# A change to a kernel

A Trainium2 kernel in raw Bass. Each change is traced through the code before it is run; then its result is given, and at the end why.

## The inputs

From the reference program:

~~~python
kernel_name = 'mk_conv_preact_d4_conv_nhwc256_r4_734199'
~~~

The reference program's inputs, by name, type and shape:

~~~text
x: float32 [8, 32, 32, 64]
L0_conv_wg: float32 [3, 3, 64]
L0_conv_wg1: float32 [3, 3, 64]
L0_conv_g_gamma: float32 [64]
L0_conv_g_beta: float32 [64]
L0_conv_g_mean: float32 [64]
L0_conv_g_var: float32 [64]
L0_conv_g1_gamma: float32 [64]
L0_conv_g1_beta: float32 [64]
L0_conv_g1_mean: float32 [64]
L0_conv_g1_var: float32 [64]
L0_conv_out_gamma: float32 [64]
L0_conv_out_beta: float32 [64]
L0_conv_out_mean: float32 [64]
L0_conv_out_var: float32 [64]
L1_conv_kernel: float32 [3, 3, 64, 64]
L1_conv_bias: float32 [64]
L2_conv_ln_g: float32 [64]
L2_conv_ln_b: float32 [64]
L2_conv_in_proj_w: float32 [256, 64]
L2_conv_conv_w: float32 [128, 4]
L2_conv_conv_b: float32 [128]
L2_conv_x_proj_w: float32 [36, 128]
L2_conv_dt_proj_w: float32 [128, 4]
L2_conv_dt_proj_b: float32 [128]
L2_conv_A_log: float32 [128, 16]
L2_conv_D: float32 [128]
L2_conv_out_proj_w: float32 [64, 128]
L2_conv_proj_w: float32 [64, 64]
L2_conv_proj_b: float32 [64]
L2_conv_skip_scale: float32 [1]
~~~

## The kernel

This version passes the check below. Parts that the changes do not touch are left out, as marked.

~~~python
import concourse.bass as bass
from concourse import mybir
from contextlib import ExitStack
fp32 = mybir.dt.float32
bf16 = mybir.dt.bfloat16
ALU = mybir.AluOpType
ACT = mybir.ActivationFunctionType
AX = mybir.AxisListType
B, H, W, C = 8, 32, 32, 64
PAIRS = B // 2
HALVES = PAIRS // 2
L = H * W
P = 128
BLK = L // P
HB = 16
BANK = 512
D_STATE = 16
# ... lines 18 to 20 left out
FRAME = (H + 2) * (W + 2)
# ... lines 22 to 29 left out
V_ALOG = V_CONVW + 4
NVEC = V_ALOG + D_STATE
MAT = ["ident", "neg_ident", "group_mean", "roll_up", "roll_down", "roll_diff", "dct"]
M = {n: i for i, n in enumerate(MAT)}
def fused_blocks(nc, x, vec, mats, conv_w, in_w, xbc_w, xdt_w, dtp_w, out_w, proj_w, out):
    ctx = ExitStack()
    with ctx:
        def sb(name, cols, dt=fp32, parts=P):
            return ctx.enter_context(nc.sbuf_tensor(name, [parts, cols], dt))
        sems = {}
        def S(name):
            if name not in sems:
                sems[name] = ctx.enter_context(nc.semaphore("s_" + name))
            return sems[name]
        xres = [sb(f"xres{k}", L) for k in range(2)]
        vecs = sb("vecs", NVEC + 32)
# ... lines 46 to 52 stand in the diff
        outw = sb("outw", C)
        projw = sb("projw", P)
        skipI = sb("skipI", P)
        diagD = sb("diagD", P)
        Amat = sb("Amat", D_STATE)
# ... lines 58 to 64 stand in the diff
            return vecs[:, V[name]:V[name] + 1]
        ident = mt("ident")
        PS = [ctx.enter_context(nc.psum_tensor(f"ps{i}", [P, 2 * BANK], fp32)) for i in range(4)]
# ... lines 68 to 74 stand in the diff
        for k in range(2):
            arena = sb(f"arena{k}", arena_cols)
            for parts, table in [(A, stage0), (D, later)]:
                t, at = {}, 0
                for name, cols in table:
                    t[name] = arena[:, at:at + cols]
                    at += cols
                parts.append(t)
            for t, tag, names in [(A[k], "a", [("st", 12), ("ag", 8), ("gn", 4)]),
                                  (D[k], "d", [("st", 12), ("ag", 8), ("gn", 4), ("m", 16), ("v", 16), ("r", 16)])]:
                for name, cols in names:
# ... lines 86 to 93 stand in the diff
        F = [{"X2": D[k]["X2"]} for k in range(2)]
        for name, at in [("SQ", ("DL", 1)), ("XN", ("DU", 0)), ("V1", ("DU", 1)), ("X3", ("XS", 0)),
                         ("T1", ("XS", 1)), ("A2", ("DL", 0)), ("T2", ("DL", 1)), ("OT", ("DU", 0))]:
            F[0][name] = D[0][at[0]][:, at[1] * L:at[1] * L + L]
        for name, at in [("SQ", "W3"), ("XN", "R1"), ("V1", "W2"), ("X3", "W4"), ("T1", "W3"), ("A2", "W2"),
                         ("T2", "R1"), ("OT", "X2")]:
            F[1][name] = D[1][at]
        UU = [D[0]["W4"], D[0]["W5"], D[1]["W4"], D[1]["W5"]]
# ... lines 102 to 111 stand in the diff
        def frm(t):
            return t[:, 0:FRAME].rearrange("p (h w) -> p h w", h=H + 2)
        def wrapped(t):
            return t[:, :].rearrange("p (h w) -> p h w", h=H)
        def blk(t, k):
            return t[:, k * P:(k + 1) * P]
        def half(t, n):
            return t[:, n * BANK:(n + 1) * BANK]
# ... lines 120 to 127 stand in the diff
            return blk(D[n // 4]["END"], n % 4)
        def turned(h, j):
            return 5 * h + [1, 3, 4, 5][j]
        ROWS_TURNED = 2
        def g_count(h, g):
# ... lines 133 to 154 left out
            if g == 3:
                return final_ps(h, k)
            return PS[2] if g == 0 and h > 0 else PS[2 * k + 1]
        def two_images(j, name):
            return D[j // 2][name][:, (j % 2) * L:(j % 2) * L + L]
# ... lines 160 to 166 stand in the diff
                dst = xres[k][:, :].rearrange("p (k b c) -> p b k c", b=2, c=C)[:, b]
                eng.dma_start(dst, x_pix[4 * h + 2 * k + b]).then_inc(S("next_x" if h else f"loaded{k}"), 16)
        out_v = out.rearrange("b l (kb kq) c -> b kq l kb c", kq=4)
        def store_quarter(eng, h, k, kq):
            src = F[k]["OT"][32 * kq:32 * kq + 32, :].rearrange("l (kb b c) -> l kb b c", b=2, c=C)
            for b in range(2):
                eng.dma_start(out_v[4 * h + 2 * k + b][kq], src[:, :, b]).then_inc(S(f"stored{k}"), 16)
        @block.sync
        def _(sp):
            for name in PRIMED:
# ... lines 177 to 199 stand in the diff
                for kq in range(2 if last_tail(h, k) else 4):
# ... lines 201 to 215 stand in the diff
                        plain(sp)
                        load_x(sp, h + 1, k)
                for s in range(4, SCANS):
                    c_row(h, s)
                    if s == SCANS - 3:
                        store_out(h, 0)
                store_out(h, 1)
            for k in range(2):
                sp.wait_ge(S(f"stored{k}"), 128 * HALVES)
        @block.gpsimd
        def _(pool):
# ... lines 227 to 229 left out
            pool.wait_ge(S("setup"), 3)
# ... lines 231 to 237 left out
            def relu_part(h, j):
                pool.wait_ge(S("sp"), 4 * h + j + 1)
                pool.wait_ge(S(f"rx{j // 2}"), 2 * h + j % 2 + 1)
                du = two_images(j, "DU")
                tt(du, du, two_images(j, "DL"), ALU.subtract).then_inc(S("spw"), 1)
            def delta_u(h, j):
                pool.wait_ge(S("delta"), 4 * h + j + 1)
                tt(two_images(j, "DU"), two_images(j, "DL"), two_images(j, "XS"), ALU.mult).then_inc(S("du"), 1)
            def state_times_c(h, s):
                pool.wait_ge(S("scan"), SCANS * h + s + 1)
                pool.wait_ge(S(f"c{s % 4}"), 16 * (D_STATE * h + s // 4 + 1))
                if s >= 2:
                    pool.wait_ge(S("sum"), SCANS * h + s - 1)
                tt(HC[s % 2], HS[s % 2], CB[s % 4], ALU.mult).then_inc(S("hc"), 1)
# ... lines 252 to 303 left out
                    if s == 50:
                        root(D[0], h, 3, 0)
            layer_root(D[1], 4 * HALVES)
            root(D[1], HALVES - 1, 3, 1)
        @block.tensor
# ... lines 309 to 315 stand in the diff
            def transposes(src, dst):
                for n in range(BLK):
                    last = nc.tensor.transpose(blk(dst, n), blk(src, n), ident)
                return last
            def group_mean(t, h, g, k):
                pe.wait_ge(S(f"group{k}"), g_stats(h, g))
                mm(g_ps(h, g, k)[:, 0:2], mt("group_mean"), t["ag"][:, 0:2], start=True, stop=True).then_inc(S(f"gmean{k}"), 1)
            def conv_taps(ps, taps, frame, n, chosen, first=0):
                for tap in chosen:
                    dy, dx = tap // 3, tap % 3
                    last = mm(half(ps, n), taps(tap), frame[:, dy + HB * n:dy + HB * n + HB, dx:dx + W],
                              start=(tap == first), stop=(tap == 8))
                return last
            def project(ps, w, src):
                for n in range(2):
                    last = mm(half(ps, n)[0:w.shape[1], :], w, half(src, n), start=True, stop=True)
                return last
            def x_channels(h, k, ps):
# ... lines 334 to 337 left out
                transposes(xres[k], ps).then_inc(S("a_xT"), 1)
            def depthwise(h, k, w, n):
                pe.wait_ge(S("a_tap"), (OFF_PE - 1) * (4 * h + 2 * k + w + 1))
                for tap in range(OFF_PE, 9):
                    dy, dx = tap // 3, tap % 3
                    last = mm(half(conv_ps(h, k, w), n), blk(diag, 9 * (1 - w) + tap), frm(A[k]["fz"])[:, dy + HB * n:dy + HB * n + HB, dx:dx + W],
                              start=False, stop=(tap == 8), skip_group_check=True)
                if n == 1:
                    last.then_inc(S(f"a_conv{w}"), 1)
            def write_all(ps):
                for n in range(2):
                    last = mm(half(ps, n), sel[:, 0:P], sel[:, 0:BANK], start=True, stop=True, skip_group_check=True)
                last.then_inc(S("a_open"), 1)
            def spin(ps, n):
                for _ in range(n):
                    mm(half(ps, 1), sel[:, 0:P], sel[:, 0:BANK], start=True, stop=True, skip_group_check=True)
            def divergence(h, k):
# ... lines 355 to 358 left out
                g, ps = img(a["g"]), img(PS[2 * k])
                for n in range(2):
                    r = slice(HB * n, HB * n + HB)
                    mm(ps[:, r, :], mt("roll_diff"), img(a["g1"])[:, r, :], start=True, stop=False)
                    mm(ps[:, r, 0:31], ident, g[:, r, 1:32], start=False, stop=False)
                    mm(ps[:, r, 31:32], ident, g[:, r, 0:1], start=False, stop=False)
                    mm(ps[:, r, 1:32], mt("neg_ident"), g[:, r, 0:31], start=False, stop=False)
                    last = mm(ps[:, r, 0:1], mt("neg_ident"), g[:, r, 31:32], start=False, stop=True)
                last.then_inc(S("a_div"), 1)
            def rolls(h, k):
# ... lines 369 to 372 left out
                project(PS[2 * k + 1], mt("roll_down"), a["Pmy"]).then_inc(S("a_rollm"), 1)
                pe.wait_ge(S("a_Py"), 4 * h + 2 * k + 2)
                pe.wait_ge(S("a_Pe"), 2 * h + k + 1)
                project(PS[2 * k], mt("roll_up"), a["R"]).then_inc(S("a_rollp"), 1)
            def conv_part(k, n, chosen):
                return conv_taps(PS[2 * k], lambda tap: blk(convw, tap), frm(D[k]["cfz"]), n, chosen)
# ... lines 379 to 384 left out
            def in_proj(h, k, b):
                d, i = D[k], 2 * h + b
                pe.wait_ge(S("xnc"), 2 * h + k + 1)
                if b == 1:
                    pe.wait_ge(S(f"rx{k}"), i)
                for n in range(2):
# ... lines 391 to 413 stand in the diff
                pe.wait_ge(S("scaled"), len(X_STEPS) * h + i + 1)
                pe.wait_ge(S("scan"), SCANS * h + s - 1)
                transposes(TB[i % 2], PS[s % 2]).then_inc(S("bb"), 1)
            def fill(h, s):
                if s in Z_STEPS:
# ... lines 419 to 421 left out
            def turn_du(h, j):
# ... lines 423 to 426 left out
                transposes(two_images(j, "DU"), PS[2]).then_inc(S("turned"), 1)
            def turn_rows(h):
                pe.wait_ge(S("kept"), turned(h, 0))
                transposes(ROWS, PS[2]).then_inc(S("turned"), 1)
            def sum_of(h, s):
                j, first = s // D_STATE, s % D_STATE == 0
                if first:
                    pe.wait_ge(S("y_read"), ONE + 4 * h + j)
                    plain(pe)
                pe.wait_ge(S("hc"), SCANS * h + s + 1)
                for n in range(2):
                    last = mm(half(PS[3], n), ident, half(HC[s % 2], n), start=first, stop=True, skip_group_check=True)
                last.then_inc(S("sum"), 1)
                if first:
                    for n in range(2):
                        mm(half(PS[3], n), diagD[:, :], half(two_images(j, "XS"), n), start=False, stop=True, skip_group_check=True)
            def skip(k):
                for n in range(BLK):
                    mm(blk(PS[2], n), blk(D[k]["XNC"], n), skipI[:, :], start=(n % 4 == 0), stop=False, skip_group_check=True)
            def out_proj(h, j):
                k, b = j // 2, j % 2
                pe.wait_ge(S("y_read"), ONE + 4 * h + j + 1)
                for n in range(BLK):
                    last = mm(blk(PS[2], n)[:, C * b:C * b + C], blk(D[k]["SZ"], BLK * b + n), outw[:, :],
                              start=False, stop=True, skip_group_check=True)
                if b == 1:
                    last.then_inc(S("mo"), 1)
# ... lines 454 to 456 left out
            def last_proj(h, k):
                pe.wait_ge(S("v1"), 2 * h + k + 1)
                project(PS[2], projw[:, :], F[k]["V1"]).then_inc(S("proj"), 1)
# ... lines 460 to 464 left out
            def first_dct(h, k):
                pe.wait_ge(S("t1"), 2 * h + k + 1)
                for n in range(BLK):
                    last = mm(blk(dct_ps(h, k), n), blk(F[k]["T1"], n), mt("dct"), start=True, stop=True, skip_group_check=True)
                last.then_inc(S("dct1"), 1)
# ... lines 470 to 472 left out
            def keep_x3(h, k):
# ... lines 474 to 477 left out
                for n in range(BLK):
                    mm(blk(final_ps(h, k), n), blk(F[k]["X3"], n), ident, start=(n % 4 == 0), stop=False, skip_group_check=True)
            def second_dct(h, k):
                pe.wait_ge(S("t2"), 2 * h + k + 1)
                for n in range(2):
                    last = mm(half(final_ps(h, k), n), mt("dct"), half(F[k]["T2"], n), start=False, stop=True, skip_group_check=True)
                last.then_inc(S("final"), 1)
# ... lines 485 to 493 left out
            for h in range(HALVES):
# ... lines 495 to 524 left out
                with pe.Fori(0, STEPS) as t:
                    for k in range(2):
# ... lines 527 to 531 left out
                        for n in range(2):
                            last = mm(half(mix, n), ident, half(a["g"], n), start=False, stop=False, skip_group_check=True)
                        last.then_inc(S(f"mix{k}"), 1)
                        for name, count, mname, src in [("c", 2 * it + 1, "roll_up", "Pmy"), ("c", 2 * it + 2, "roll_down", "sden"),
                                                        ("e", it + 1, "ident", "X")]:
                            pe.wait_ge(S(f"a{k}_{name}"), count)
                            for n in range(2):
                                last = mm(half(mix, n), mt(mname), half(a[src], n), start=False, stop=(name == "e"), skip_group_check=True)
                        last.then_inc(S(f"mix{k}"), 1)
# ... lines 541 to 549 left out
                n2_pixels(h, 0)
                conv_part(1, 1, range(9)).then_inc(S("c_conv"), 1)
                spin(PS[1], 8)
                xn_channels(h, 0)
                group_mean(D[1], h, 2, 1)
# ... lines 555 to 580 stand in the diff
                    if s == 2:
                        pe.wait_ge(S("rx1"), 2 * h + 2)
                        turn_du(h, 0)
                    if s == 3:
                        turn_rows(h)
                    if s == 5:
                        pe.wait_ge(S("kept"), 5 * h + ROWS_TURNED)
                        turn_du(h, 1)
                    if s == 23:
                        if h + 1 < HALVES:
                            pe.wait_ge(S("group1"), g_var(h + 1, 0))
                        else:
                            pe.wait_ge(S("kept"), turned(h, 1))
                        turn_du(h, 2)
                    if s == 28:
                        pe.wait_ge(S("kept"), turned(h, 2))
                        turn_du(h, 3)
                    if s == 32:
                        pe.wait_ge(S("kept"), turned(h, 3))
                        skip(0)
                    if h + 1 < HALVES:
                        if s == 7:
                            pe.wait_ge(S("kept"), turned(h, 1))
# ... lines 604 to 656 left out
        def _(act):
            def av(out_, in_, func, scale=1.0, bias=0.0, accum_out=None):
                return nc.scalar.activation(out_, in_, func, bias=bias, scale=scale, accum_out=accum_out)
# ... lines 660 to 663 left out
            av(dtw[:, :], PS[3][:, 0:P], ACT.Identity).then_inc(S("dtw"), 1)
            act.wait_ge(S("vecs"), 16)
            av(Amat[:, :], vecs[:, V_ALOG:V_ALOG + D_STATE], ACT.Exp).then_inc(S("dtw"), 1)
            act.wait_ge(S("par"), 6)
            act.wait_ge(S("setup"), 3 + len(PE_TAPS) + 6)
# ... lines 669 to 681 left out
            def first_tap(h, k, w):
                act.wait_ge(S("a_fz"), 2 * h + k + 1)
                if h > 0:
# ... lines 685 to 688 left out
                    elif w == 0:
                        act.wait_ge(S("y_read"), ONE + 4 * h)
# ... lines 691 to 695 left out
                av(img(conv_ps(h, k, w)), frm(A[k]["fz"])[:, 0:H, 0:W], ACT.Identity, vecs[:, col:col + 1]).then_inc(S("a_tap0"), 1)
            def squares(h, k):
                a = A[k]
                act.wait_ge(S("a_sobel"), 2 * h + k + 1)
                av(a["Dc"][:, 0:L], a["R"][:, 0:L], ACT.Square, 0.5).then_inc(S(f"a{k}_sq"), 1)
                av(a["Kx"][:, 0:L], a["XY"][:, 0:L], ACT.Square, 0.5).then_inc(S(f"a{k}_sq"), 1)
                act.wait_ge(S(f"a{k}_sq"), 2 * h + 2)
                av(a["X"][:, 0:L], a["Dc"][:, 0:L], ACT.Identity, 1.0, 1.0)
                av(a["Y"][:, 0:L], a["Kx"][:, 0:L], ACT.Identity, 1.0, 1.0).then_inc(S("a_XYone"), 1)
# ... lines 705 to 743 left out
                av([D, F][g][k]["SQ"], (PS[2] if g == 1 else PS[2 * k])[:, :], ACT.Square).then_inc(S("csq"), 1)
            def layer_scale(h, k):
                act.wait_ge(S("xnT"), 2 * h + k + 1)
                av(D[k]["XNC"], PS[2 * k + 1][:, :], ACT.Identity, vc("ln_g"), vc("ln_b")).then_inc(S("xnc"), 1)
            def silu_x(h, k, b):
# ... lines 749 to 760 stand in the diff
                av(d["DL"][:, cols], PS[2 * k][:, :], ACT.Abs, 1.0, vc("m_dt_b")).then_inc(S(f"absx{k}"), 1)
            def exp_of(h, j):
                act.wait_ge(S(f"absx{j // 2}"), 2 * h + j % 2 + 1)
                av(two_images(j, "DL"), two_images(j, "DL"), ACT.Exp, -1.0).then_inc(S("ex"), 1)
# ... lines 765 to 778 stand in the diff
            def decay(h, s):
                if s < SCANS:
                    j, q = s // D_STATE, s % 2
                    if s % D_STATE == 0:
# ... lines 783 to 785 left out
                    if s % D_STATE == 0:
                        plain(act)
                    av(DA[q], two_images(j, "DL"), ACT.Exp, Amat[:, s % D_STATE:s % D_STATE + 1]).then_inc(S("da"), 1)
            def keep_du(h, j):
                act.wait_ge(S("turned"), turned(h, j))
                if j >= 2:
                    act.wait_ge(S("scaled"), len(X_STEPS) * h + sum(1 for s in X_STEPS if s < D_STATE * (j - 1)))
                if j == 0:
                    act.wait_ge(S("delta"), 4 * h + 3)
                    av(D[1]["W4"], PS[2][:, :], ACT.Identity).then_inc(S("kept"), 1)
                elif j == 2:
                    av(D[1]["W4"], PS[2][:, :], ACT.Identity).then_inc(S("kept"), 1)
                else:
                    av(D[0]["END"], half(PS[2], 0), ACT.Identity)
# ... lines 800 to 815 stand in the diff
                    act.wait_ge(S("kept"), turned(h, j) if i else 5 * h + ROWS_TURNED)
# ... lines 817 to 825 stand in the diff
            def scale(h, k):
                act.wait_ge(S("dct1"), 2 * h + k + 1)
                act.wait_ge(S(f"group{k}"), g_shift(h, 3))
                a2, ps = F[k]["A2"].rearrange("p (k w) -> p w k", k=H), dct_ps(h, k)[:, :].rearrange("p (w k) -> p w k", w=W)
                av(a2[:, :, 1:H], ps[:, :, 1:H], ACT.Identity, D[k]["gn"][:, 0:1])
                av(a2[:, :, 0:1], ps[:, :, 0:1], ACT.Identity, D[k]["gn"][:, 0:1], D[k]["gn"][:, 1:2]).then_inc(S("a2"), 1)
# ... lines 832 to 834 left out
            def copy_out(h, k):
                act.wait_ge(S("final"), 2 * h + k + 1)
                cols = slice(0, BANK if last_tail(h, k) else L)
                av(F[k]["OT"][:, cols], final_ps(h, k)[:, cols], ACT.Identity).then_inc(S("ot"), 1)
            def keep_x(h, k, ps):
                act.wait_ge(S("a_xT"), 2 * h + k + 1)
                av(xres[k][:, :], ps[:, :], ACT.Identity).then_inc(S("a_x"), 1)
# ... lines 842 to 863 left out
            def small_group_var(t, h, g, k):
                ag, step, n0 = t["ag"], S(f"gstep{k}"), 5 * g_count(h, g) - 4
                act.wait_ge(S(f"gmean{k}"), g_count(h, g))
                av(ag[:, 2:3], g_ps(h, g, k)[:, 0:1], ACT.Identity, -1.0 / L).then_inc(step, 1)
                av(ag[:, 3:4], g_ps(h, g, k)[:, 1:2], ACT.Identity, 1.0 / L, par[:, 11:12]).then_inc(step, 1)
# ... lines 869 to 896 left out
            for h in range(HALVES):
# ... lines 898 to 950 left out
                for k in range(2):
# ... lines 952 to 954 left out
                    gnorm(D[k], frm(D[k]["cfz"])[:, 1:33, 1:33], img(xres[k]), h, 1, k).then_inc(S("c_fz"), 1)
                norm2(h, 0)
                square(h, 0, 0)
                layer_scale(h, 0)
                norm2(h, 1)
                silu_z(h, 0, 0)
# ... lines 961 to 982 stand in the diff
                silu_x(h, 1, 1)
                for j in range(3):
# ... lines 985 to 1002 stand in the diff
                    if s + 3 in X_STEPS:
                        scaled_input(h, s + 3)
                    if s == 7:
                        keep_du(h, 1)
# ... lines 1007 to 1010 left out
                    if s == D_STATE - 1:
# ... lines 1012 to 1059 left out
        def _(dve):
# ... lines 1061 to 1068 left out
            dve.wait_ge(S("vecs"), 16)
            for n, name in enumerate(["g", "g1", "out"]):
                ts(par[:, 6 + n:7 + n], vc(name + "_var"), BN_EPS, None, ALU.add).then_inc(S("setup"), 1)
            dve.wait_ge(S("mats"), 16)
            for t in PE_TAPS:
# ... lines 1074 to 1081 stand in the diff
            dve.memset(par[:, 12:13], LN_EPS).then_inc(S("setup"), 1)
# ... lines 1083 to 1088 stand in the diff
                link(tt(par[:, 10:11], vc(name + "_mean"), par[:, 9:10], ALU.mult))
                ts(par[:, 2 * n:2 * n + 1], par[:, 9:10], 1.0, None, ALU.mult).then_inc(S("par"), 1)
                stt(par[:, 2 * n + 1:2 * n + 2], vc(name + "_beta"), f, par[:, 10:11], ALU.mult, ALU.subtract).then_inc(S("par"), 1)
                dve.wait_ge(S("par"), 2 * n + 2)
            def stats(src, t, h, g, k):
                step, n0 = S(f"gstep{k}"), 5 * g_count(h, g) - 5
                nc.vector.bn_stats(t["st"][:, 0:6], half(src, 0)).then_inc(step, 1)
                nc.vector.bn_stats(t["st"][:, 6:12], half(src, 1)).then_inc(step, 1)
# ... lines 1097 to 1100 left out
            def group_var(t, h, g, k):
# ... lines 1102 to 1105 left out
                stt(t["ag"][:, 4:5], t["ag"][:, 2:3], t["ag"][:, 2:3], t["ag"][:, 3:4], ALU.mult, ALU.subtract).then_inc(step, 1)
# ... lines 1107 to 1121 left out
            def center(k, h, g):
                d, step, n0 = D[k], S(f"lstep{k}"), 4 * h + 2 * g
                ps = PS[2] if g == 1 else PS[2 * k]
                dve.wait_ge(S(["n2T", "mo"][g]), 2 * h + k + 1)
                nc.vector.reduce_sum(d["m"][:, :], v3(ps), axis=AX.X).then_inc(step, 1)
# ... lines 1127 to 1132 left out
                tt(v3(ps), v3(ps), d["m"][:, :].unsqueeze(2).to_broadcast([P, 16, C]), ALU.subtract).then_inc(S("xc"), 1)
# ... lines 1134 to 1140 left out
            def normalize(k, h, g):
                d, t = D[k], [D, F][g][k]
                dve.wait_ge(S("lrstd"), 4 * h + 2 * g + k + 1)
                tt(v3(t["XN"]), v3(PS[2] if g == 1 else PS[2 * k]), d["r"][:, :].unsqueeze(2).to_broadcast([P, 16, C]), ALU.mult).then_inc(S(["xn", "xn2"][g]), 1)
            def sobel(h, k):
# ... lines 1146 to 1154 left out
                tt(Y, fr[:, :, 2:34], fr[:, :, 0:32], ALU.subtract).then_inc(sob, 1)
# ... lines 1156 to 1159 left out
                tt(img(a["R"]), X[:, 2:34, :], X[:, 0:32, :], ALU.subtract)
                dve.wait_ge(sob, 4 * h + 4)
                stt(img(a["XY"]), Y[:, 1:33, :], 2.0, img(a["XY"]), ALU.mult, ALU.add).then_inc(S("a_sobel"), 1)
            def taps(h, k, w):
# ... lines 1164 to 1166 left out
                for tap in range(1, OFF_PE):
# ... lines 1168 to 1170 left out
                    stt(t, frm(A[k]["fz"])[:, 0:H, tap:tap + W], vecs[:, col:col + 1], t, ALU.mult, ALU.add).then_inc(S("a_tap"), 1)
            def denominator(h, k):
# ... lines 1173 to 1175 left out
                tt(a["XY"][:, 0:L], a["X"][:, 0:L], a["Y"][:, 0:L], ALU.mult).then_inc(S("a_XY"), 1)
                tt(den, a["X"][:, 0:L], a["Y"][:, 0:L], ALU.add).then_inc(S("a_den"), 1)
# ... lines 1178 to 1180 left out
            def fractions(h, k):
# ... lines 1182 to 1188 left out
                stt(a["Kx"], den, -2 * DT, a["Y"][:, 0:L], ALU.mult, ALU.mult)
                stt(a["Ky"], den, -2 * DT, a["X"][:, 0:L], ALU.mult, ALU.mult).then_inc(S("a_K"), 1)
# ... lines 1191 to 1205 left out
            def y_neighbours(h, k):
# ... lines 1207 to 1211 left out
                tt(a["Pmy"], a["Ky"], a["G1"], ALU.subtract).then_inc(S("a_Py"), 1)
                tt(a["R"], a["Ky"], a["G1"], ALU.add).then_inc(S("a_Py"), 1)
            def x_neighbours(h, k):
                a = A[k]
                dve.wait_ge(S(f"a{k}_G"), 2 * h + 2)
                tt(a["Pmx"], a["Kx"], a["G"], ALU.subtract)
# ... lines 1218 to 1224 left out
            def products(h, k, t):
# ... lines 1226 to 1228 left out
                dve.wait_ge(S(f"mix{k}"), ONE + 2 * it)
# ... lines 1230 to 1233 left out
            def previous(h, k, t):
                a, it = A[k], STEPS * h + t
                dve.wait_ge(S(f"mix{k}"), ONE + 2 * it + 1)
                tt(img(a["g"]), img(a["P0"]), img(PS[2 * k + 1]), ALU.mult).then_inc(S(f"a{k}_g"), 1)
            def new_h(h, k, t):
                a = A[k]
                dve.wait_ge(S(f"mix{k}"), ONE + 2 * (STEPS * h + t + 1))
# ... lines 1241 to 1247 left out
            def add_stage0(h, k):
                dve.wait_ge(S("a_bnout"), 2 * h + k + 1)
                tt(xres[k][:, :], xres[k][:, :], A[k]["X"][:, 0:L], ALU.add).then_inc(S("mid_step"), 1)
# ... lines 1251 to 1259 left out
            def causal(h, k, b):
                d, i = D[k], 2 * h + b
                dve.wait_ge(S(f"xi{k}"), i + 1)
                if b == 1:
                    dve.wait_ge(S(f"xs{k}"), i)
                w = [vecs[:, V_CONVW + t:V_CONVW + t + 1] for t in range(4)]
                ts(d["XI"], PS[2 * k][:, :], w[3], None, ALU.mult).then_inc(S(f"cconv{k}"), 1)
                for t in range(1, 4):
# ... lines 1268 to 1284 stand in the diff
            def one_plus(h, j):
                e = two_images(j, "DL")
                dve.wait_ge(S("ex"), 4 * h + j + 1)
                ts(UU[j], e, 1.0, None, ALU.add).then_inc(S("uu"), 1)
                dve.wait_ge(S("uu"), 4 * h + j + 1)
                stt(e, UU[j], -1.0, e, ALU.add, ALU.subtract).then_inc(S("sp"), 1)
            def delta(h, j):
# ... lines 1292 to 1296 left out
                tt(two_images(j, "DL"), UU[j], two_images(j, "DU"), ALU.add).then_inc(S("delta"), 1)
            def first_relu_part(h):
                du = two_images(0, "DU")
                dve.wait_ge(S("sp"), 4 * h + 1)
                dve.wait_ge(S("rx0"), 2 * h + 1)
                tt(du, du, two_images(0, "DL"), ALU.subtract).then_inc(S("first_du"), 1)
            def first_delta_u(h):
                dve.wait_ge(S("delta"), 4 * h + 1)
                tt(two_images(0, "DU"), two_images(0, "DL"), two_images(0, "XS"), ALU.mult).then_inc(S("first_du"), 1)
            def scan_step(h, s):
                j, q = s // D_STATE, s % 2
                dve.wait_ge(S("bb"), SCANS * h + s + 1)
                if s in Z_STEPS:
                    tt(PS[q][:, :], two_images(j, "DU"), PS[q][:, :], ALU.mult).then_inc(S("dbu"), 1)
# ... lines 1311 to 1315 left out
            def gate(h, j):
                dve.wait_ge(S("sum"), SCANS * h + D_STATE * (j + 1))
                tt(two_images(j, "SZ"), PS[3][:, :], two_images(j, "SZ"), ALU.mult).then_inc(S("y_read"), 1)
# ... lines 1319 to 1327 left out
            for h in range(HALVES):
# ... lines 1329 to 1389 left out
                variance(0, h, 0)
                add_conv(h, 1)
                normalize(0, h, 0)
                x2_norm(h, 1)
                causal(h, 0, 0)
# ... lines 1395 to 1425 stand in the diff
                    if s % D_STATE == 0:
                        dve.wait_ge(S("du"), 3 * h + s // D_STATE)
                    scan_step(h, s)
                    if s > D_STATE and s % D_STATE == 1:
                        gate(h, s // D_STATE - 1)
                    if s == D_STATE + 1:
# ... lines 1432 to 1450 left out
            nc.vector.tensor_copy(half(F[1]["OT"], 1), half(final_ps(h, 1), 1)).then_inc(S("ot"), 1)
def kernel(**inputs):
# ... lines 1453 to 1458 left out
    cols = []
    for n in VEC:
        if n[0] in "go" and n != "skip":
            cols.append(two(v["L0_conv_" + n]))
        elif n == "conv_bias":
            cols.append(two(v["L1_conv_bias"]))
        elif n in ("ln_g", "ln_b", "proj_b"):
            cols.append(two(v["L2_conv_" + n]))
        elif n == "m_conv_b":
            cols.append(v["L2_conv_conv_b"])
        elif n == "m_dt_b":
            cols.append(v["L2_conv_dt_proj_b"])
        elif n == "m_D":
            cols.append(v["L2_conv_D"])
        else:
            cols.append(np.broadcast_to(v["L2_conv_skip_scale"], (P,)))
# ... lines 1475 to 1478 left out
    vec = np.concatenate([np.stack(cols, axis=1), two(wg), two(wg1), v["L2_conv_conv_w"], v["L2_conv_A_log"], row32], axis=1)
# ... lines 1480 to 1496 left out
    conv_w = np.zeros((P, 9, P), np.float32)
    proj_w = np.zeros((P, P), np.float32)
    in_w = np.zeros((P, 2, 2 * P), np.float32)
    for b in range(2):
        s = slice(b * C, b * C + C)
        conv_w[s, :, s] = conv.transpose(1, 0, 2)
        proj_w[s, s] = v["L2_conv_proj_w"].T
        in_w[s, b] = v["L2_conv_in_proj_w"].T
    xw = v["L2_conv_x_proj_w"]
    xbc_w = np.concatenate([xw[4:].T] * 3, axis=1)
    arrays = {"x": v["x"], "vec": vec, "mats": mats, "conv_w": conv_w.reshape(P, 9 * P), "in_w": in_w.reshape(P, 4 * P),
              "xbc_w": xbc_w, "xdt_w": xw[:4], "dtp_w": v["L2_conv_dt_proj_w"].T,
# ... lines 1509 to 1511 left out
    args = [nc.dram_tensor(k, a.shape, mybir.dt.from_np(a.dtype), kind="ExternalInput").ap() for k, a in arrays.items()]
    out = nc.dram_tensor("out", (B, H, W, C), fp32, kind="ExternalOutput").ap()
# ... lines 1514 to 1516 left out
~~~

## The check

Each version is built for the chip and then run in the instruction-level simulator with its race detector on. The run must end, and the outputs must be finite and agree with the reference within bounds. A version can fail by a data race, a semaphore race, a deadlock, NaN or inf, wrong values, a read of memory that it has not written, or a refusal by the build. The simulator fills memory that was never written with NaN and refuses most reads of bytes that still belong to an earlier tile. The race detector takes semaphore waits and drains, with what follows from them, as order. Queue order serves between TensorE's matmuls and transposes, except in the row-tile case below; on another engine it does not order a compute instruction's write after an earlier compute instruction's read, whatever the distance. It also counts as data races, when nothing orders them, two engines on one PSUM bank and 32-partition quadrant, reads included; two matmuls from different row tiles of one tiling mode into one bank and quadrant; and two Pool instructions in which different Q7 cores both read or both write the same 16 partitions, the cores being counted from each operand's start partition. A wait on an engine's compute instruction covers its earlier compute instructions. Most reads of SBUF or PSUM bytes last written under another tensor's name are refused, padding included.

## Change 1, to the kernel above

~~~diff
--- before.py
+++ after.py
@@ -46,7 +46,8 @@
         mat = sb("mat", len(MAT) * P)
         convw = sb("convw", 9 * P)
         inw = sb("inw", 8 * C)
-        xbcw = sb("xbcw", P)
+        xbcw = sb("xbcw", 96)
+        xbc2 = sb("xbc2", 2 * P)
         dtw = sb("dtw", P)
         xdtw = sb("xdtw", P, parts=4)
         dtpw = sb("dtpw", P, parts=4)
@@ -58,7 +59,7 @@
         par = sb("par", 16)
         cpow = sb("cpow", 16)
         diag = sb("diag", 18 * P)
-        sel = ctx.enter_context(nc.sbuf_tensor("sel", [96, D_STATE * P], bf16))
+        sel = ctx.enter_context(nc.sbuf_tensor("sel", [96, BANK], bf16))
         def mt(name):
             return mat[:, M[name] * P:(M[name] + 1) * P]
         def vc(name):
@@ -68,7 +69,7 @@
         ROWS34 = (H + 2) * W
         stage0 = [("fz", FRAME), ("fr", FRAME), ("hw", H * (W + 2)), ("X", ROWS34), ("Y", ROWS34)]
         stage0 += [(n, L) for n in ["XY", "sden", "R", "Dc", "Kx", "Ky", "g", "g1", "G", "G1", "Pmx", "Pmy", "P0", "Pe", "Sc"]]
-        later = [("cfz", FRAME), ("XNC", L), ("SZ", 2 * L), ("DL", 2 * L), ("DU", 2 * L), ("XS", 2 * L), ("BCS", L), ("HI", L // 2)]
+        later = [("cfz", FRAME), ("XNC", L), ("SZ", 2 * L), ("DL", 2 * L), ("DU", 2 * L), ("XS", 2 * L), ("BCS", L // 2), ("BT", L // 2)]
         later += [(n, L) for n in ["W0", "W1", "W2", "W3", "W4", "W5", "R1", "X2"]]
         arena_cols = max(sum(n for _, n in stage0), sum(n for _, n in later))
         A, D = [], []
@@ -86,8 +87,6 @@
                     t[name] = sb(f"{tag}{name}{k}", cols)
             d = D[k]
             d["BCS"] = d["BCS"].bitcast(bf16)
-            d["HI32"] = d["HI"]
-            d["HI"] = d["HI"].bitcast(bf16)
             d["END"] = arena[:, sum(n for _, n in later):][:, 0:BANK]
             for name, w in [("N2", 0), ("SQ", 2), ("XN", 3), ("XI", 0)]:
                 d[name] = d[f"W{w}"]
@@ -102,10 +101,11 @@
         DA, HS = [[D[0][f"W{2 * m + q}"] for q in range(2)] for m in (0, 2)]
         ROWS = sb("ROWS", L)[:, :]
         TB = [ROWS, D[1]["R1"]]
-        BT = D[0]["HI32"].rearrange("p (k j n) -> p k j n", k=BLK, n=D_STATE)
+        BT = D[0]["BT"].rearrange("p (k j n) -> p k j n", k=BLK, n=D_STATE)
+        BT_PAIRS = D[0]["BT"].rearrange("p (k q m) -> p k q m", k=BLK, q=2)
         CB = [D[0]["W2"], D[0]["W3"], D[1]["W0"], D[1]["W1"]]
         HC = [D[1]["W2"], D[1]["W3"]]
-        rows = nc.dram_tensor("bc_rows", [4, 2 * D_STATE, L], fp32, kind="Internal").ap()
+        rows = nc.dram_tensor("c_rows", [2, 2 * D_STATE, L], fp32, kind="Internal").ap()
         block = ctx.enter_context(nc.Block())
         def img(t):
             return t[:, 0:L].rearrange("p (h w) -> p h w", h=H)
@@ -120,8 +120,9 @@
         SCANS = 4 * D_STATE
         X_STEPS = [s for s in range(9, SCANS, 2)]
         Z_STEPS = [s for s in range(SCANS) if s not in X_STEPS]
-        def rows_f32(j):
-            return ROWS[32 * j:32 * j + 32, :]
+        def rows_of(k, part):
+            at = 64 * k + 32 * part
+            return ROWS[at:at + 32, :]
         def du_block(j, n):
             if j % 2 == 0:
                 return blk(D[1]["W4"], n)
@@ -160,7 +161,7 @@
         def plain(eng):
             eng.sem_inc(S("waited"), 1)
         ONE = 1
-        PRIMED = ["mix0", "mix1", "bcs0", "bcs1", "y_read"]
+        PRIMED = ["mix0", "mix1", "y_read"]
         x_pix = x.rearrange("b (k q) w c -> b (q w) k c", q=4)
         def load_x(eng, h, k):
             for b in range(2):
@@ -177,23 +178,20 @@
                 sp.sem_inc(S(name), 1)
             sp.dma_start(vecs[:, :], vec).then_inc(S("vecs"), 16)
             sp.dma_start(mat[:, :], mats).then_inc(S("mats"), 16)
-            for dst, src in [(convw[:, :], conv_w), (inw[:, :], in_w), (xbcw[:, 0:96], xbc_w), (xbcw[:, 96:P], xbc_w[:, 0:32]), (xdtw[:, :], xdt_w), (dtpw[:, :], dtp_w),
+            for dst, src in [(convw[:, :], conv_w), (inw[:, :], in_w), (xbcw[:, :], xbc_w), (xdtw[:, :], xdt_w), (dtpw[:, :], dtp_w),
                              (outw[:, :], out_w), (projw[:, :], proj_w)]:
                 sp.dma_start(dst, src).then_inc(S("weights"), 16)
-            def store_rows(h, j):
-                sp.wait_ge(S("bcf"), 4 * h + j + 1)
-                if j > 1:
-                    sp.wait_ge(S(f"rows{j % 2}"), 32 * h + 16)
-                sp.dma_start(rows[j], rows_f32(j)).then_inc(S(f"rows{j % 2}"), 16)
-            def load_row(dst, j, row, done):
-                sp.dma_start(dst[:, :], rows[j, row, :].partition_broadcast(P)).then_inc(S(done), 16)
+            def store_rows(h, k):
+                sp.wait_ge(S("kept_c"), 2 * h + k + 1)
+                sp.dma_start(rows[k], rows_of(k, 1)).then_inc(S(f"rows{k}"), 16)
             def c_row(h, s):
                 j = s // D_STATE
-                if s % D_STATE == 0:
-                    sp.wait_ge(S(f"rows{j % 2}"), 32 * h + 16 * (j // 2 + 1))
+                if s % (2 * D_STATE) == 0:
+                    sp.wait_ge(S(f"rows{j // 2}"), 16 * h + 16)
                 if s >= 4:
                     sp.wait_ge(S("hc"), SCANS * h + s - 3)
-                load_row(CB[s % 4], j, D_STATE + s % D_STATE, f"c{s % 4}")
+                row = rows[j // 2, D_STATE * (j % 2) + s % D_STATE, :]
+                sp.dma_start(CB[s % 4][:, :], row.partition_broadcast(P)).then_inc(S(f"c{s % 4}"), 16)
             def store_out(h, k):
                 sp.wait_ge(S("ot"), 2 * h + k + (2 if last_tail(h, k) else 1))
                 plain(sp)
@@ -201,15 +199,13 @@
                     store_quarter(sp, h, k, kq)
             for h in range(HALVES):
                 store_rows(h, 0)
-                store_rows(h, 1)
                 c_row(h, 0)
                 c_row(h, 1)
-                store_rows(h, 2)
                 sp.wait_ge(S("xs1"), 2 * h + 2)
                 plain(sp)
                 c_row(h, 2)
                 c_row(h, 3)
-                store_rows(h, 3)
+                store_rows(h, 1)
                 if h + 1 < HALVES:
                     for k in range(2):
                         sp.wait_ge(S("X2"), 2 * h + k + 1)
@@ -309,7 +305,7 @@
         def _(pe):
             mm = nc.tensor.matmul
             pe.wait_ge(S("mats"), 16)
-            pe.wait_ge(S("weights"), 16 * 8)
+            pe.wait_ge(S("weights"), 16 * 7)
             mm(PS[3][:, 0:P], xdtw[:, :], dtpw[:, :], start=True, stop=True).then_inc(S("dtw_ps"), 1)
             pe.wait_ge(S("dtw"), 1)
             pe.wait_ge(S("setup"), 3 + len(PE_TAPS) + 1)
@@ -391,23 +387,31 @@
                     last = mm(half(PS[2 * k], n), inw[:, 2 * P * b:2 * P * b + P], half(d["XNC"], n), start=True, stop=True)
                 last.then_inc(S(f"xi{k}"), 1)
                 if b == 1:
-                    pe.wait_ge(S(f"r1{k}"), i)
-                    pe.wait_ge(S("bcf"), 4 * h + 2 * k + 1)
+                    pe.wait_ge(S(f"sz{k}"), i)
                 for n in range(2):
                     last = mm(half(PS[2 * k + 1], n), inw[:, 2 * P * b + P:2 * P * b + 2 * P], half(d["XNC"], n), start=True, stop=True)
                 last.then_inc(S(f"z{k}"), 1)
-            def x_proj(h, k, b):
+            def dt_proj(h, k, b):
                 i = 2 * h + b
-                xs = D[k]["XS"][:, b * L:b * L + L]
                 pe.wait_ge(S(f"xs{k}"), i + 1)
-                project(PS[2 * k], dtw[:, :], xs).then_inc(S(f"dt{k}"), 1)
-                pe.wait_ge(S(f"sz{k}"), i + 1)
-                project(PS[2 * k + 1], xbcw[:, :], xs).then_inc(S(f"bc{k}"), 1)
+                project(PS[2 * k], dtw[:, :], D[k]["XS"][:, b * L:b * L + L]).then_inc(S(f"dt{k}"), 1)
+            def bc_proj(h, k):
+                pe.wait_ge(S("xbc2"), 1)
+                pe.wait_ge(S(f"xs{k}"), 2 * h + 2)
+                pe.wait_ge(S(f"sz{k}"), 2 * h + 2)
+                for n in range(2):
+                    for b in range(2):
+                        last = mm(half(PS[2 * k + 1], n), xbc2[:, b * P:b * P + P], half(D[k]["XS"][:, b * L:b * L + L], n),
+                                  start=(b == 0), stop=(b == 1))
+                last.then_inc(S(f"bc{k}"), 1)
             def b_rows(h, s):
                 if s >= 2:
                     pe.wait_ge(S("scan"), SCANS * h + s - 1)
+                j = s // D_STATE
+                at = 16 * (D_STATE * (j % 2) + s % D_STATE)
+                row = sel[:, at:at + 1]
                 for n in range(2):
-                    last = mm(half(PS[s % 2], n), blk(sel, s % D_STATE), half(two_images(s // D_STATE, "BCS"), n)[0:96, :], start=True, stop=True)
+                    last = mm(half(PS[s % 2], n), row.to_broadcast([96, P]), half(D[j // 2]["BCS"], n)[0:96, :], start=True, stop=True)
                 last.then_inc(S("bb"), 1)
             def turn_scaled(h, s):
                 i = X_STEPS.index(s)
@@ -555,26 +559,28 @@
                 in_proj(h, 0, 0)
                 n2_pixels(h, 1)
                 spin(PS[3], 14)
-                x_proj(h, 0, 0)
+                dt_proj(h, 0, 0)
                 in_proj(h, 0, 1)
                 xn_channels(h, 1)
                 in_proj(h, 1, 0)
-                x_proj(h, 0, 1)
-                x_proj(h, 1, 0)
+                dt_proj(h, 0, 1)
+                bc_proj(h, 0)
+                dt_proj(h, 1, 0)
                 in_proj(h, 1, 1)
-                pe.wait_ge(S("r10"), 2 * h + 2)
                 pe.wait_ge(S("rx0"), 2 * h + 2)
-                pe.wait_ge(S("bcs0"), ONE + 2 * h + 2)
+                pe.wait_ge(S("kept_c"), 2 * h + 1)
+                pe.wait_ge(S("split"), 2 * h + 1)
                 plain(pe)
                 b_rows(h, 0)
                 b_rows(h, 1)
-                x_proj(h, 1, 1)
+                dt_proj(h, 1, 1)
+                bc_proj(h, 1)
                 b_rows(h, 2)
-                pe.wait_ge(S("r11"), 2 * h + 2)
-                pe.wait_ge(S("bcf"), 4 * h + 4)
+                pe.wait_ge(S("r11"), h + 1)
+                pe.wait_ge(S("kept_c"), 2 * h + 2)
                 for s in range(1, SCANS):
                     if s == 2 * D_STATE - 2:
-                        pe.wait_ge(S("bcs1"), ONE + 4 * h + 4)
+                        pe.wait_ge(S("split"), 2 * h + 2)
                         plain(pe)
                     fill(h, s + 2)
                     sum_of(h, s - 1)
@@ -749,12 +755,9 @@
                 i = 2 * h + b
                 act.wait_ge(S(f"cconv{k}"), 4 * i + 4)
                 av(D[k]["XS"][:, b * L:b * L + L], D[k]["XI"], ACT.Silu, 1.0, vc("m_conv_b")).then_inc(S(f"xs{k}"), 1)
-            def first_part(h, k, b):
-                d, i = D[k], 2 * h + b
-                act.wait_ge(S(f"bc{k}"), i + 1)
-                if b == 1:
-                    act.wait_ge(S(f"bcs{k}"), ONE + (i if k == 0 else 4 * h + 2))
-                av(d["HI"][0:96, :], PS[2 * k + 1][0:96, :], ACT.Identity).then_inc(S(f"bfpart{k}"), 1)
+            def first_part(h, k):
+                act.wait_ge(S(f"bc{k}"), h + 1)
+                av(D[k]["BCS"][0:96, :], PS[2 * k + 1][0:96, :], ACT.Identity).then_inc(S(f"bfpart{k}"), 1)
             def abs_x(h, k, b):
                 d, i, cols = D[k], 2 * h + b, slice(b * L, b * L + L)
                 act.wait_ge(S(f"dt{k}"), i + 1)
@@ -765,14 +768,11 @@
             def ln_of(h, j):
                 act.wait_ge(S("sp"), 4 * h + j + 1)
                 av(UU[j], UU[j], ACT.Ln).then_inc(S("ln"), 1)
-            def middle(h, k, b):
-                d, i, cols = D[k], 2 * h + b, slice(b * L, b * L + L)
-                act.wait_ge(S(f"r1{k}"), i + 1)
-                av(d["BCS"][0:96, cols], d["R1"][0:96, :], ACT.Identity).then_inc(S(f"bfpart{k}"), 1)
-            def hi_rows(h, b):
-                cols = slice(b * L, b * L + L)
-                act.wait_ge(S("bcs1"), ONE + 4 * h + 2 * b + 1)
-                av(D[1]["BCS"][0:32, cols], D[1]["HI"][0:32, :], ACT.Identity).then_inc(S("bcs1"), 1)
+            def middle(h, k):
+                d = D[k]
+                act.wait_ge(S(f"r1{k}"), h + 1)
+                av(d["BCS"][64:96, :], d["R1"][64:96, :], ACT.Identity).then_inc(S(f"bfpart{k}"), 1)
+                av(d["BCS"][32:64, :], d["R1"][32:64, :], ACT.Identity).then_inc(S(f"bfpart{k}"), 1)
             def silu_z(h, k, b):
                 act.wait_ge(S(f"z{k}"), 2 * h + b + 1)
                 av(D[k]["SZ"][:, b * L:b * L + L], PS[2 * k + 1][:, :], ACT.Silu).then_inc(S(f"sz{k}"), 1)
@@ -800,16 +800,15 @@
                     av(D[1]["END"], half(PS[2], 1), ACT.Identity).then_inc(S("kept"), 1)
             def keep_b(h):
                 act.wait_ge(S("turned"), 5 * h + ROWS_TURNED)
-                act.wait_ge(S("bcs0"), ONE + 2 * h + 2)
-                ps = PS[2][:, :].rearrange("p (k j n) -> p k j n", k=BLK, n=2 * D_STATE)
-                av(BT, ps[:, :, :, 0:D_STATE], ACT.Identity).then_inc(S("kept"), 1)
+                ps = PS[2][:, :].rearrange("p (k q m) -> p k q m", k=BLK, q=2)
+                av(BT_PAIRS, ps[:, :, :, 0:2 * D_STATE], ACT.Identity).then_inc(S("kept"), 1)
             def scaled_input(h, s):
                 i, j = X_STEPS.index(s), s // D_STATE
                 if i == 0:
                     for r in range(2):
-                        act.wait_ge(S(f"rows{r}"), 32 * h + 32)
+                        act.wait_ge(S(f"rows{r}"), 16 * h + 16)
                 if i == 1:
-                    act.wait_ge(S("bcs1"), ONE + 4 * h + 4)
+                    act.wait_ge(S("split"), 2 * h + 2)
                 if i > 1:
                     act.wait_ge(S("bb"), SCANS * h + X_STEPS[i - 2] + 1)
                 if i == 0 or X_STEPS[i - 1] // D_STATE < j:
@@ -817,9 +816,10 @@
                 for n in range(BLK):
                     last = av(blk(TB[i % 2], n), du_block(j, n), ACT.Identity, BT[:, n, j, s % D_STATE:s % D_STATE + 1])
                 last.then_inc(S("scaled"), 1)
-            def keep_rows(h, k, b):
-                act.wait_ge(S(f"bc{k}"), 2 * h + b + 1)
-                av(rows_f32(2 * k + b), PS[2 * k + 1][96:128, :], ACT.Identity).then_inc(S("bcf"), 1)
+            def keep_rows(h, k):
+                act.wait_ge(S(f"bc{k}"), h + 1)
+                av(rows_of(k, 0), PS[2 * k + 1][0:32, :], ACT.Identity)
+                av(rows_of(k, 1), PS[2 * k + 1][96:128, :], ACT.Identity).then_inc(S("kept_c"), 1)
             def copy_x3(h, k):
                 act.wait_ge(S("n3T"), 2 * h + k + 1)
                 av(F[k]["T1"], pixel_ps(h, k)[:, :], ACT.Identity).then_inc(S("t1"), 1)
@@ -961,22 +961,16 @@
                 silu_x(h, 0, 0)
                 square(h, 1, 0)
                 abs_x(h, 0, 0)
-                first_part(h, 0, 0)
-                keep_rows(h, 0, 0)
-                middle(h, 0, 0)
                 layer_scale(h, 1)
                 silu_z(h, 0, 1)
                 silu_x(h, 0, 1)
                 silu_z(h, 1, 0)
                 abs_x(h, 0, 1)
                 silu_x(h, 1, 0)
-                first_part(h, 0, 1)
-                keep_rows(h, 0, 1)
+                first_part(h, 0)
+                keep_rows(h, 0)
                 abs_x(h, 1, 0)
-                middle(h, 0, 1)
-                first_part(h, 1, 0)
-                keep_rows(h, 1, 0)
-                middle(h, 1, 0)
+                middle(h, 0)
                 for j in range(3):
                     exp_of(h, j)
                 silu_z(h, 1, 1)
@@ -985,18 +979,16 @@
                     ln_of(h, j)
                 abs_x(h, 1, 1)
                 decay(h, 0)
-                hi_rows(h, 0)
-                first_part(h, 1, 1)
-                keep_rows(h, 1, 1)
+                first_part(h, 1)
+                keep_rows(h, 1)
                 decay(h, 1)
-                middle(h, 1, 1)
+                middle(h, 1)
                 decay(h, 2)
                 exp_of(h, 3)
                 decay(h, 3)
                 for s in range(4, SCANS):
                     decay(h, s)
                     if s == 4:
-                        hi_rows(h, 1)
                         keep_du(h, 0)
                     if s == 5:
                         keep_b(h)
@@ -1074,8 +1066,8 @@
                 ts(blk(diag, t), ident, vecs[:, V_WG + t:V_WG + t + 1], None, ALU.mult).then_inc(S("setup"), 1)
             ts(skipI[:, :], ident, vc("skip"), None, ALU.mult)
             ts(diagD[:, :], ident, vc("m_D"), None, ALU.mult)
-            nc.vector.tensor_copy(sel[:, :].rearrange("k (j m) -> k j m", m=P),
-                                  vecs[0:96, NVEC:NVEC + D_STATE].unsqueeze(2).to_broadcast([96, D_STATE, P])).then_inc(S("setup"), 1)
+            nc.vector.tensor_copy(sel[:, :].rearrange("k (j m) -> k j m", m=16),
+                                  vecs[0:96, NVEC:NVEC + 32].unsqueeze(2).to_broadcast([96, 32, 16])).then_inc(S("setup"), 1)
             for k in range(2):
                 dve.memset(A[k]["fz"], 0.0).then_inc(S("setup"), 1)
             dve.memset(par[:, 11:12], GN_EPS).then_inc(S("setup"), 1)
@@ -1083,6 +1075,14 @@
             dve.memset(par[:, 13:14], H ** 0.5).then_inc(S("setup"), 1)
             dve.wait_ge(S("dtw"), 2)
             link(ts(Amat[:, :], Amat[:, :], -1.0, None, ALU.mult))
+            dve.wait_ge(S("weights"), 16 * 7)
+            for b in range(2):
+                part = xbc2[:, b * P:b * P + P].rearrange("k (q m) -> k q m", m=32)
+                mine, other = slice(D_STATE * b, D_STATE * b + D_STATE), slice(D_STATE * (1 - b), D_STATE * (1 - b) + D_STATE)
+                dve.memset(part[:, :, other], 0.0)
+                nc.vector.tensor_copy(part[:, 0:3, mine], xbcw[:, :].rearrange("k (q m) -> k q m", m=32)[:, :, 0:D_STATE])
+                last = nc.vector.tensor_copy(part[:, 3, mine], xbcw[:, D_STATE:2 * D_STATE])
+            last.then_inc(S("xbc2"), 1)
             dve.wait_ge(S("bn_rstd"), 2)
             for n, (name, f) in enumerate([("g", DT), ("g1", DT), ("out", 1.0)]):
                 link(stt(par[:, 9:10], vc(name + "_gamma"), f, par[:, 6 + n:7 + n], ALU.mult, ALU.mult))
@@ -1268,17 +1268,14 @@
                     dve.wait_ge(S(f"cconv{k}"), 4 * i + t)
                     stt(d["XI"][:, t:L], PS[2 * k][:, 0:L - t], w[3 - t], d["XI"][:, t:L], ALU.mult, ALU.add)\
                         .then_inc(S(f"cconv{k}"), 1)
-            def rest(h, k, b):
-                d, i = D[k], 2 * h + b
-                dve.wait_ge(S(f"bfpart{k}"), 2 * i + 1)
-                tt(d["R1"][0:96, :], PS[2 * k + 1][0:96, :], d["HI"][0:96, :], ALU.subtract).then_inc(S(f"r1{k}"), 1)
-            def parts(h, k, b):
-                d, i, cols = D[k], 2 * h + b, slice(b * L, b * L + L)
-                dve.wait_ge(S(f"bfpart{k}"), 2 * i + 2)
-                tt(d["BCS"][64:96, cols], d["R1"][64:96, :], d["BCS"][64:96, cols], ALU.subtract)\
-                    .then_inc(S("lo0" if k == 0 else "bcs1"), 1)
-                if k == 0:
-                    nc.vector.tensor_copy(d["BCS"][0:32, cols], d["HI"][0:32, :]).then_inc(S("bcs0"), 1)
+            def rest(h, k):
+                d = D[k]
+                dve.wait_ge(S(f"bfpart{k}"), 3 * h + 1)
+                tt(d["R1"][0:96, :], PS[2 * k + 1][0:96, :], d["BCS"][0:96, :], ALU.subtract).then_inc(S(f"r1{k}"), 1)
+            def last_part(h, k):
+                d = D[k]
+                dve.wait_ge(S(f"bfpart{k}"), 3 * h + 3)
+                tt(d["BCS"][64:96, :], d["R1"][64:96, :], d["BCS"][64:96, :], ALU.subtract).then_inc(S("split"), 1)
             def relu_x(h, k, b):
                 dve.wait_ge(S(f"absx{k}"), 2 * h + b + 1)
                 ts(D[k]["DU"][:, b * L:b * L + L], PS[2 * k][:, :], vc("m_dt_b"), 0.0, ALU.add, ALU.max).then_inc(S(f"rx{k}"), 1)
@@ -1395,31 +1392,27 @@
                 center(1, h, 0)
                 variance(1, h, 0)
                 relu_x(h, 0, 0)
-                rest(h, 0, 0)
                 normalize(1, h, 0)
-                parts(h, 0, 0)
                 causal(h, 0, 1)
                 causal(h, 1, 0)
                 relu_x(h, 0, 1)
-                rest(h, 0, 1)
                 relu_x(h, 1, 0)
-                parts(h, 0, 1)
-                rest(h, 1, 0)
+                rest(h, 0)
                 causal(h, 1, 1)
+                last_part(h, 0)
                 one_plus(h, 0)
                 one_plus(h, 1)
                 first_relu_part(h)
-                parts(h, 1, 0)
                 one_plus(h, 2)
                 delta(h, 0)
                 first_delta_u(h)
                 relu_x(h, 1, 1)
                 dve.wait_ge(S("first_du"), 2 * h + 2)
                 scan_step(h, 0)
-                rest(h, 1, 1)
                 delta(h, 1)
+                rest(h, 1)
                 scan_step(h, 1)
-                parts(h, 1, 1)
+                last_part(h, 1)
                 delta(h, 2)
                 one_plus(h, 3)
                 for s in range(2, SCANS):
~~~

### Trace

1. Diff order.
 - `xbcw` shrinks to 96 columns; new `xbc2` has 256.
 - `sel` becomes [96, 512] bf16.
 - `later`: `BCS` L//2, `HI` replaced by `BT` L//2; everything after it moves down 512 columns, `END` included.
 - `BT`/`BT_PAIRS` views; DRAM `rows` becomes [2, 32, L].
 - `rows_of(k, part)`; `PRIMED` loses bcs0, bcs1.
 - SP: 7 weight DMAs; `store_rows` per pair; `c_row` index and waits.
 - PE: `dt_proj`, `bc_proj` into PS[2k+1], `b_rows` with a broadcast column, new waits.
 - ACT: `first_part`, `middle`, `keep_b`, `keep_rows` (now two reads), `scaled_input` waits, new order.
 - DVE: `sel` fill, `xbc2` build, `rest`, `last_part`, new order.

2. Weights. The list is convw, inw, xbcw, xdtw, dtpw, outw, projw: 7, matching `16 * 7` in both places. `xbc2` for b=0: groups q=0..2 receive B columns at m 0..15, q=3 receives C columns, and m 16..31 is zero. For b=1 the halves swap. The memset and the copies write disjoint columns, all 128 in total. `bc_proj` waits `xbc2` ≥ 1, so no unwritten read.

3. `bc_proj` result. Accumulation `start=(b == 0)` then b=1, one bank per n. Rows 0..31 hold B of image 2k (0..15) and of 2k+1 (16..31), repeated at 32 and 64; rows 96..127 hold C in the same order. The groups per bank do not interleave, so no has_written bit is lost.

4. `sel`. 32 selectors of 16 columns give 512 columns; `vecs` has NVEC+32 columns, filled by its whole-tensor DMA. The building of `row32` is left out. `at` peaks at 16*31 = 496, inside. The zero-step weight lies within the fast-load step range of −1,023 to 1,024. The moving operand is `BCS` bitcast to 1024 bf16, half n 512 wide. `write_all` uses 0:512, which still fits.

5. Split arithmetic. `first_part` puts hi in all 96 rows; `rest` computes PS − hi; `middle` puts bf16(R1) in rows 64..95 and 32..63; `last_part` replaces 64..95 with the remainder. hi+mid+lo is complete. `bfpart` rises 3 per h: waits 3h+1 and 3h+3 match. `middle` overwrites BCS after `r1`, which follows DVE's read. Legal start quadrants: 0, 32, 64, 96.

6. Rows. ROWS row = 64k + 32·part + 16b + n. Transposed, each 128 block is (q=2, m=64), and 0:32 is B. `BT_PAIRS` index k·64+q·32+16b+n equals `BT` index k·64+j·16+n with j=2q+b. `c_row` reads `rows[j//2, 16*(j%2)+s%16]`, the C rows. `rows{k}` gains 16 per h, matching both waits.

7. Arena. New `later` = 1156+1024+8192+512+512+8192 = 19588; stage0 = 2312+1088+2176+15360 = 20936, so the size is unchanged and `END` (19588..20100) fits. Could the shifted W, R1, X2 or END collide with stage 0 of the same or next half? Much of that code is left out; nothing printed shows a collision.

8. Deadlock? PE: dt(0,0), in(0,1), in(1,0), dt(0,1), bc(0), dt(1,0), in(1,1). `bc_proj(h,0)` needs xs0 and sz0 at 2h+2, both earlier in ACT's list than `first_part(h,0)`. `split` 2h+1 comes from `last_part(h,0)`, after `middle(h,0)`, after `rest(h,0)`. `bc_proj(h,1)` needs sz1, xs1 at 2h+2, issued by ACT before `first_part(h,1)`. `rest(h,1)` needs that alone. No cycle appears.

9. PE overwrites. `b_rows(h,0..1)` write PS[0], PS[1]: rx0 covers `relu_x`, `kept_c` 2h+1 covers ACT's reads of PS[1], `split` 2h+1 covers `rest(h,0)`. Later writes to PS[3] follow `r11` and `kept_c` 2h+2. `scaled_input` i=1 writes D[1]["R1"] after `split` 2h+2, which follows the last reader. Closed.

10. PSUM readers among themselves. Formerly `rest` read partitions 0:96 and `keep_rows` only 96:128, different quadrants. Now `keep_rows` has `av(rows_of(k, 0), PS[2 * k + 1][0:32, :], ...)`, quadrant 0, while `rest` has `tt(d["R1"][0:96, :], PS[2 * k + 1][0:96, :], ...)`. The Trainium skill's PSUM page says two engines on one bank and quadrant collide even when both only read. Is anything ordering them?

11. k=0. ACT: `first_part(h, 0)`, `keep_rows(h, 0)`, `abs_x(h, 1, 0)`. DVE: `relu_x(h, 1, 0)`, then `rest(h, 0)`. `relu_x(h,1,0)` waits `absx1` ≥ 2h+1, raised by `abs_x(h,1,0)`, after `keep_rows(h,0)`. That wait covers the earlier ACT reads, so `rest(h,0)` is ordered behind them.

12. k=1. ACT: `abs_x(h,1,1)`, `decay(h,0)`, `first_part(h,1)`, `keep_rows(h,1)`, `decay(h,1)`. DVE: `relu_x(h,1,1)`, `scan_step(h,0)`, `delta(h,1)`, `rest(h,1)`, `scan_step(h,1)`.
 - `relu_x(h,1,1)` waits `absx1` 2h+2: before `first_part(h,1)`.
 - `scan_step(h,0)` prints a `bb` 1 wait, and consumes decay 0, also earlier.
 - `delta(h,1)` has left-out waits; its inputs are UU[1] from `ln_of`, issued before `abs_x(h,1,1)`, and Pool's DU. Neither needs `keep_rows(h,1)`.
 - `rest(h,1)` waits `bfpart1` ≥ 3h+1, met by `first_part` alone.
 In the other direction, `keep_rows(h,1)` waits only `bc1` ≥ h+1, raised by PE, not by DVE.

13. With h=0: `bfpart1` reaches 1, DVE starts reading PS[3][0:96], and ACT next reads PS[3][0:32], same two banks, quadrant 0. `kept_c` 2 is waited by PE and SP, after the fact. `r11` is waited by ACT only in `middle(h,1)`, later. The pair is unordered and runs at almost the same moment.

14. Weighing. Layout, counts and values hold; the deadlock search found nothing. The hidden lines of `delta` or `scan_step` would have to wait for an ACT instruction in or after `keep_rows(h,1)` to close step 13, and their operands give no cause. The forecast is a PSUM bank conflict between ACT `keep_rows(h,1)` and DVE `rest(h,1)`, in the first half.

Verdict before the run: it fails with a data race (chance of passing: 7 in 100).

### Result

The version failed with a data race.

~~~text
PsumBankConflict: PSUM bank conflict (core 0): DVE READ(ps3) and the earlier Activation READ(ps3) both use PSUM bank 6, partitions 0-31, and nothing orders them: the earlier instruction is Activation instruction #121 and engine DVE is only synchronized with Activation instructions through #120.
Prior Instruction I-3561 : ACT Activation wait:S[s_bc1]>=1 out=[dt.float32@ROWS_set+65536:[[1024, 32], [1, 1024]]] in=[dt.float32@ps3_set:[[1024, 32], [1, 1024]], 0, 1, 0] func=ActivationFunctionType.Identity 
Current Instruction I-5168 : DVE TensorTensor wait:S[s_bfpart1]>=1 out=[dt.float32@arena1_set+17540:[[20936, 96], [1, 1024]]] in=[dt.float32@ps3_set:[[1024, 96], [1, 1024]], dt.bfloat16@arena1_set+20744:[[41872, 96], [1, 1024]]] op=AluOpType.subtract  update:S[s_r11]++1
Prior Instruction Traceback:
  File
~~~

## Trying a fix

Steps 10, 12 and 13 found this fault. Activation #121 (I-3561) is `keep_rows(h, 1)`'s added read of `PS[3][0:32]`; DVE I-5168 is `rest(h, 1)`. Its `bfpart1` >= 1 reaches only #120, `first_part`. The missing order belongs in `rest`, through `kept_c`, since `keep_rows` runs first anyway.

~~~diff
--- before.py
+++ after.py
@@ -1272,4 +1272,5 @@
                 d = D[k]
                 dve.wait_ge(S(f"bfpart{k}"), 3 * h + 1)
+                dve.wait_ge(S("kept_c"), 2 * h + k + 1)
                 tt(d["R1"][0:96, :], PS[2 * k + 1][0:96, :], d["BCS"][0:96, :], ALU.subtract).then_inc(S(f"r1{k}"), 1)
             def last_part(h, k):
~~~

`kept_c` rises on the second read in `keep_rows`, so the wait covers both reads and `first_part`. The counts are 2h+1 and 2h+2 in Activation's order. `keep_rows` waits only for PE's `bc`, which needs no `rest` of the same pair, so no cycle appears. For k=0 the order held already and the wait is harmless. The remaining risk is a second fault behind this one, likely in the shifted arena, whose left-out users cannot be checked. Chance of passing: 83 in 100.

The patched version failed with a data race.

~~~text
RaceCondition: Single-core race (core 0)
WRITE(arena1) without proper synchronization with prior op WRITE(arena1) which is Activation instruction #497, but this WRITE is only synchronized with Activation instructions through #494.
Prior Instruction I-4128 : ACT Activation wait:S[s_a_conv0]>=4 out=[dt.float32@arena1_set+12744:[[20936, 128], [1, 1024]]] in=[dt.float32@ps3_set:[[1024, 128], [1, 1024]], dt.float32@par_set+3:[[16, 128], [1, 1]], dt.float32@par_set+2:[[16, 128], [1, 1]], 0] func=ActivationFunctionType.Relu  update:S[s_a1_gg1]++1
Current Instruction I-4131 : ACT Activation wait:S[s_group1]>=15 out=[dt.float32@arena1_set+13476:[[20936, 128], [1, 32], [32, 31]]] in=[dt.float32@ps2_set+1:[[1024, 128], [32, 32], [1, 31]], 0, dt.float32@dgn1_set:[[4, 128], [1, 1]], 0] func=ActivationFunctionType.Identity 
~~~

### A second try, on top of the first

The first fault is gone; another that it hid now shows. I-4128 writes `arena1` 12744, which is `A[1]["g1"]`, to 13768, and its `a_conv0` >= 4 places it in h=1. I-4131 is `scale(0, 1)`, writing `F[1]["A2"]`, that is `W2`, at 13444 + 32 = 13476. The numbers #497 and #494 are Activation's. The change cut `BCS` plus `HI`, 1536 columns, to `BCS` plus `BT`, 1024, so `W2` moved from 13956, past `g1`, onto it. The next half's stage 0 already runs beside this tail, so a wait alone would let A2 destroy a `g1` likely still needed. The old offsets must return. A gap of 512 columns before `BCS` restores `W0` to `X2`, `END` and `BT`, and gives `BCS` the place of the old second image.

~~~diff
--- before.py
+++ after.py
@@ -70,5 +70,5 @@
         stage0 = [("fz", FRAME), ("fr", FRAME), ("hw", H * (W + 2)), ("X", ROWS34), ("Y", ROWS34)]
         stage0 += [(n, L) for n in ["XY", "sden", "R", "Dc", "Kx", "Ky", "g", "g1", "G", "G1", "Pmx", "Pmy", "P0", "Pe", "Sc"]]
-        later = [("cfz", FRAME), ("XNC", L), ("SZ", 2 * L), ("DL", 2 * L), ("DU", 2 * L), ("XS", 2 * L), ("BCS", L // 2), ("BT", L // 2)]
+        later = [("cfz", FRAME), ("XNC", L), ("SZ", 2 * L), ("DL", 2 * L), ("DU", 2 * L), ("XS", 2 * L), ("gap", L // 2), ("BCS", L // 2), ("BT", L // 2)]
         later += [(n, L) for n in ["W0", "W1", "W2", "W3", "W4", "W5", "R1", "X2"]]
         arena_cols = max(sum(n for _, n in stage0), sum(n for _, n in later))
~~~

`later` totals 20100, `END` ends at 20612, and `arena_cols` stays 20936, so no space is added. `W2` starts again at 13956, beyond `g1`. `BT` takes the old `HI` bytes, and `BCS` at 10884 takes bytes that served image 2k+1 to the last scans before, so its late life meets no new stage-0 tile. The risk left is its slightly earlier first write, or a fault in the second half that no run has reached. Chance of passing: 85 in 100.

The patched version passed the check.

The pass confirms that the `kept_c` wait and the restored offsets together close both faults, in the simulator and not on a chip. The patch cures them, with slightly more order than needed: `rest` also waits for the copy of rows 96:128, and for `k=0` `absx1` already gave the order. The saving in `later` becomes a gap, while `arena_cols` never depended on it. That `g1` was still needed was a guess at left-out lines. The wait was run alone in the first try; the gap was never run without it.

## Why change 1 failed

The rule for the first fault stands in the check's text and in the Trainium skill's PSUM page: two engines on one bank and 32-partition quadrant conflict when nothing orders them, reads included. Before the change `keep_rows` read only 96:128, a quadrant that `rest` does not touch. That page measured ScalarE reads against VectorE reads on trn2 raising `PSUM_COLLISION` with mostly wrong data, so on a chip the error and wrong values are to be expected when the reads overlap. This kernel was not run on one.

The second fault has another rule: two tables over one arena share bytes safely only while their lifetimes at those bytes are apart and ordered, and an unchanged `arena_cols` does not show that. Here tail tiles of one half live beside stage-0 tiles of the next. What protected them was where the wide tiles began, which the narrower `BCS` changed for every tile listed after it.

The trace in hindsight. The forecast was right for the first failure. Steps 12 and 13 decided it: they found the same pair, the same `bfpart1` wait and the first half. Step 12 rested on the left-out waits of `delta` and `scan_step`; the message settles that doubt, since DVE was synchronized only through #120. Step 13's "almost the same moment" is a guess; the message shows missing order, not timing. Step 11's clearance of `k=0` through `absx1` agrees with the first report being on `ps3`.

Step 7 asked the right question and left it open. Its totals hold, 19588 columns against 20936, but they speak of size alone. The run after the first try answered it: the 512-column shift did collide with stage 0 of the next half. Laying the printed offsets of both tables side by side shows the new overlap of `W2` with `g1`; that both are live together needed the left-out order or a run. Step 14's claim that the layout holds was therefore false for the arena, and went further than step 7 had shown. The patched version returns the tiles from `W0` on to their old columns and passes.

To carry over. When a copy out of PSUM is widened or moved to another quadrant, list the other engines' reads and writes of that bank and quadrant and check that each is ordered before or after the copy, for each `k` separately, since neighbouring waits may protect only one. When a tile in a shared arena changes width, recompute the offset of each tile after it and compare the overlaps with the other table before and after, not just the totals; each new overlap needs lifetimes that are apart and ordered.
